# Distance between the product and the reduction in the Vector engine's attention pipeline of a gated cross-attention and MoE block

A Trainium2 kernel in raw Bass, reviewed for correctness before it was run.

## The reference

~~~python
import numpy as np
import jax
import jax.numpy as jnp
def _softmax(x, axis=-1):
    return jax.nn.softmax(x, axis=axis)
def _gelu(x):
    return jax.nn.gelu(x, approximate=True)
def _silu(x):
    return jax.nn.silu(x)
def _sigmoid(x):
    return jax.nn.sigmoid(x)
def _layernorm(x, axis=-1, eps=1e-05):
    m = jnp.mean(x, axis=axis, keepdims=True)
    v = jnp.var(x, axis=axis, keepdims=True)
    return (x - m) / jnp.sqrt(v + eps)
def _scatter_add(tgt, idx, src, axis=0):
    return tgt.at[idx].add(src)
def _segment_sum(src, seg, n):
    return jax.ops.segment_sum(src, seg, n)
kernel_name = 'mk_flamingo_gated_d1_seqx_r8_4a287d'
def setup_inputs(seed: int=0):
    np.random.seed(seed)
    _w = jnp.asarray
    def _rec_inputs():
        import jax
        import jax.numpy as jnp
        _rk = jax.random.key(seed)
        x = 0.0003765 + 1 * jax.random.normal(jax.random.fold_in(_rk, 1), (8, 128, 256), jnp.float32)
        _lenS = 128 - jax.random.randint(jax.random.fold_in(_rk, 7), (8,), 0, max(1, 128 // 4) + 1, jnp.int32)
        _lenS2 = 128 - jax.random.randint(jax.random.fold_in(_rk, 8), (8,), 0, max(1, 128 // 4) + 1, jnp.int32)
        _ctx_2048P = jax.random.normal(jax.random.fold_in(_rk, 11), (8, 16, 256), jnp.float32)
        _ctx_2048c = jax.random.dirichlet(jax.random.fold_in(_rk, 511), 0.3 * jnp.ones((16,), jnp.float32), (8, 128))
        _ctx_2048t = jnp.einsum('bsk,bkd->bsd', _ctx_2048c, _ctx_2048P)
        _ctx_2048t = _ctx_2048t * jax.lax.rsqrt(jnp.mean(jnp.square(_ctx_2048t)) + 1e-12) * 0.953939
        ctx_2048 = -0.000292821 + 1.00034 * (_ctx_2048t + 0.3 * jax.random.normal(jax.random.fold_in(_rk, 611), (8, 128, 256), jnp.float32))
        _g = jax.random.normal(jax.random.fold_in(_rk, 9001), (2, 1), jnp.float32)
        _g = jnp.sign(_g) * jnp.maximum(jnp.abs(_g), 1.0) + (_g == 0) * 1.0
        g_xattn = _g[0]
        g_ffn = _g[1]
        return (x, ctx_2048, g_xattn, g_ffn)
    x, ctx_2048, g_xattn, g_ffn = _rec_inputs()
    def _L0_xattn_setup():
        import jax, jax.numpy as jnp
        import numpy as np
        key = jax.random.key(seed)
        k1, k2, k3, k4, k5 = jax.random.split(key, 5)
        B, D_MODEL, L = (2, 128, 256)
        HEAD_DIM = 8
        H = D_MODEL // HEAD_DIM
        return {'k': jax.random.normal(k1, (B, D_MODEL, L), dtype=jnp.float32), 'v': jax.random.normal(k2, (B, D_MODEL, L), dtype=jnp.float32), 'q': jax.random.normal(k3, (B, D_MODEL, L), dtype=jnp.float32), 'ssm_kernel': jax.random.normal(k4, (H, L), dtype=jnp.float32), 'D': jax.random.normal(k5, (H,), dtype=jnp.float32), 'head_dim': HEAD_DIM}
    _L0_xattn_all = _L0_xattn_setup()
    _L0_xattn_in = {k: v for k, v in _L0_xattn_all.items() if k in ('ssm_kernel', 'D')}
    del _L0_xattn_all
    def _L0_ffn_setup():
        import math
        import jax, jax.numpy as jnp
        import numpy as np
        NUM_EXPERTS = 8
        TOP_K = 2
        CAP_FACTOR = 1.25
        D_MODEL = 256
        D_HIDDEN = 1024
        B, S = (4, 256)
        key = jax.random.key(seed)
        ks = jax.random.split(key, 6)
        x = jax.random.normal(ks[0], (B, S, D_MODEL), dtype=jnp.float32)
        gating_w = jax.random.normal(ks[1], (D_MODEL, NUM_EXPERTS), dtype=jnp.float32) * (1.0 / math.sqrt(D_MODEL))
        w1 = jax.random.normal(ks[2], (NUM_EXPERTS, D_MODEL, D_HIDDEN), dtype=jnp.float32) * (1.0 / math.sqrt(D_MODEL))
        b1 = jnp.zeros((NUM_EXPERTS, D_HIDDEN), dtype=jnp.float32)
        w2 = jax.random.normal(ks[3], (NUM_EXPERTS, D_HIDDEN, D_MODEL), dtype=jnp.float32) * (1.0 / math.sqrt(D_HIDDEN))
        b2 = jnp.zeros((NUM_EXPERTS, D_MODEL), dtype=jnp.float32)
        return {'x': x, 'gating_w': gating_w, 'w1': w1, 'b1': b1, 'w2': w2, 'b2': b2}
    _L0_ffn_all = _L0_ffn_setup()
    _L0_ffn_in = {k: v for k, v in _L0_ffn_all.items() if k in ('gating_w', 'w1', 'b1', 'w2', 'b2')}
    del _L0_ffn_all
    return {'x': x, 'ctx_2048': ctx_2048, 'g_xattn': g_xattn, 'g_ffn': g_ffn, 'L0_xattn_ssm_kernel': _L0_xattn_in['ssm_kernel'], 'L0_xattn_D': _L0_xattn_in['D'], 'L0_ffn_gating_w': _L0_ffn_in['gating_w'], 'L0_ffn_w1': _L0_ffn_in['w1'], 'L0_ffn_b1': _L0_ffn_in['b1'], 'L0_ffn_w2': _L0_ffn_in['w2'], 'L0_ffn_b2': _L0_ffn_in['b2']}
def reference(x, ctx_2048, g_xattn, g_ffn, L0_xattn_ssm_kernel, L0_xattn_D, L0_ffn_gating_w, L0_ffn_w1, L0_ffn_b1, L0_ffn_w2, L0_ffn_b2):
    import jax
    import jax.numpy as jnp
    def _L0_xattn_ref(k, v, q, ssm_kernel, D, head_dim):
        import jax, jax.numpy as jnp
        import numpy as np
        B, HD, L = k.shape
        H = HD // head_dim
        fft_size = 2 * L
        k_ = k.reshape(B, H, head_dim, L)
        v_ = v.reshape(B, H, head_dim, L)
        q_ = q.reshape(B, H, head_dim, L)
        kv = jnp.einsum('bhil,bhjl->bijhl', k_, v_)
        kv_f = jnp.fft.rfft(kv, n=fft_size)
        kernel_f = jnp.fft.rfft(ssm_kernel, n=fft_size)
        y = jnp.fft.irfft(kv_f * kernel_f, n=fft_size)[..., :L]
        out = y + kv * D[None, None, None, :, None]
        out = jnp.einsum('bijhl,bhil->bjhl', out, q_)
        out = jnp.transpose(out, (0, 2, 1, 3)).reshape(B, H * head_dim, L)
        return out.astype(k.dtype)
    def _L0_ffn_ref(x, gating_w, w1, b1, w2, b2):
        import math
        import jax, jax.numpy as jnp
        import numpy as np
        NUM_EXPERTS = 8
        TOP_K = 2
        CAP_FACTOR = 1.25
        D_MODEL = 256
        D_HIDDEN = 1024
        B, S = (4, 256)
        b, s, d = x.shape
        x_flat = x.reshape(-1, d)
        T = x_flat.shape[0]
        num_items = T * TOP_K
        capacity = int(math.ceil(num_items / NUM_EXPERTS * CAP_FACTOR))
        gates = jax.nn.softmax(x_flat @ gating_w, axis=-1)
        topk_w, topk_idx = jax.lax.top_k(gates, TOP_K)
        norm_w = topk_w / (jnp.sum(topk_w, axis=-1, keepdims=True) + 1e-08)
        flat_e = topk_idx.reshape(-1)
        flat_t = jnp.repeat(jnp.arange(T, dtype=jnp.int32), TOP_K)
        flat_w = norm_w.reshape(-1)
        onehot = (flat_e[:, None] == jnp.arange(NUM_EXPERTS)[None, :]).astype(jnp.int32)
        pos_all = jnp.cumsum(onehot, axis=0) - 1
        position = jnp.take_along_axis(pos_all, flat_e[:, None].astype(jnp.int32), axis=1)[:, 0]
        valid = position < capacity
        pos_scatter = jnp.where(valid, position, capacity)
        buf = jnp.zeros((NUM_EXPERTS, capacity, d), dtype=x.dtype)
        buf = buf.at[flat_e, pos_scatter].set(x_flat[flat_t], mode='drop')
        h = jnp.maximum(jnp.einsum('ecd,edh->ech', buf, w1) + b1[:, None, :], 0.0)
        out_e = jnp.einsum('ech,ehd->ecd', h, w2) + b2[:, None, :]
        pos_gather = jnp.minimum(position, capacity - 1)
        gathered = out_e[flat_e, pos_gather]
        w_eff = jnp.where(valid, flat_w, 0.0)
        out_flat = jnp.zeros_like(x_flat).at[flat_t].add(gathered * w_eff[:, None])
        return out_flat.reshape(b, s, d)
    x = x + jnp.tanh(g_xattn[0]) * _L0_xattn_ref(ctx_2048, ctx_2048, _layernorm(x, axis=-1), L0_xattn_ssm_kernel, L0_xattn_D, 8)
    x = x + jnp.tanh(g_ffn[0]) * _L0_ffn_ref(_layernorm(x, axis=-1), L0_ffn_gating_w, L0_ffn_w1, L0_ffn_b1, L0_ffn_w2, L0_ffn_b2)
    return x
_drawn_inputs = setup_inputs
def setup_inputs(seed=0):
    import zlib
    import numpy as np
    out = dict(_drawn_inputs(seed))
    spreads = {'L0_ffn_b1': (0.0, 0.8), 'L0_ffn_b2': (0.0, 2.0)}
    factors = {'L0_ffn_gating_w': 3.597, 'L0_ffn_w1': 3.887, 'L0_ffn_w2': 3.213}
    for name, (base, spread) in spreads.items():
        noise = np.random.default_rng([zlib.crc32(name.encode()), seed]).standard_normal(out[name].shape)
        drawn = base * np.exp(spread * noise) if base else spread * noise
        out[name] = jnp.asarray(drawn.astype(out[name].dtype))
    for name, factor in factors.items():
        out[name] = (out[name] * factor).astype(out[name].dtype)
    return out
~~~

## The kernel before

This version passed the check below.

Parts that the change does not touch are left out, as marked.

~~~python
from contextlib import ExitStack
import concourse.bass as bass
from concourse import mybir
F32 = mybir.dt.float32
F32R = mybir.dt.float32r
F16 = mybir.dt.float16
BF16 = mybir.dt.bfloat16
I32 = mybir.dt.int32
U32 = mybir.dt.uint32
ALU = mybir.AluOpType
ACT = mybir.ActivationFunctionType
AX_X = mybir.AxisListType.X
P = 128
HEAD_DIM = 8
TOP_K = 2
LN_EPS = 1e-5
NORM_EPS = 1e-8
OUT_OF_BOUNDS = 8192.0
def wait_for(engine, semaphore, value):
    if not isinstance(value, int) or value > 0:
        engine.wait_ge(semaphore, value)
def build_gated_block(nc, x, ctx, g_xattn, g_ffn, ssm_kernel, D_skip, gating_w, w1, b1, w2, b2, out):
    B, S, DM = x.shape
    H, L = ssm_kernel.shape
    E, _, HID = w1.shape
    HALVES = DM // P
    T = B * S
    CAP = -(-T * TOP_K * 5 // (E * 4))
    SLOTS = E * CAP
    TILES = SLOTS // P
    PAIRS = E // 2
    TPP = TILES // PAIRS
    CH = HID // P
    KVW = B * HEAD_DIM * HEAD_DIM
    HEAD_RING = 4
    KV_RING = 4
    SKEW = 2
    PROD_RING = 8
    SUM_LAG = 2
    HB = HEAD_DIM // 2
    HEAD_LOOPS = H // HEAD_RING
    GB = B // 2
    ENDS = 4
    EB = B // ENDS
    assert S == P and H * HEAD_DIM == P and L == DM and HALVES == 2 and KVW == 512
    assert 2 * CAP == TPP * P and TPP == 5 and CH == 8
    ROW = P + L
    skewed = nc.dram_tensor("skewed_kernels", (H, P * (ROW + 1)), F32, kind="Internal").ap()
    tokens_dram = nc.dram_tensor("tokens_dram", (T, DM), F32, kind="Internal").ap()
    PLANES = TOP_K + 1
    EARLY = TPP * (PAIRS - 1) + 3
    picks_dram = nc.dram_tensor("picks_dram", (PLANES * T, DM), F32, kind="Internal").ap()
    with ExitStack() as stack:
        def sb(name, shape, dt=F32):
            return stack.enter_context(nc.sbuf_tensor(name, shape, dt))
        def ps(name, shape, dt=F32):
            return stack.enter_context(nc.psum_tensor(name, shape, dt))
        def sem(name):
            return stack.enter_context(nc.semaphore(name))
        x_sb = sb("x_sb", [P, B, DM])
        ctx_sb = sb("ctx_sb", [P, B, DM])
        xn_sb = sb("xn_sb", [P, B, DM])
        ctxT = sb("ctxT", [P, HALVES, B, P])
        qT = sb("qT", [P, HALVES, B, P])
        attnT = sb("attnT", [P, HALVES, B, P])
        kern_sb = sb("kern_sb", [H, P + L])
        D_sb = sb("D_sb", [H, 1])
        toep = [sb(f"toep{i}", [P, L]) for i in range(HEAD_RING)]
        kv_space = sb("kv_space", [P, 2 * HALVES * KVW])
        prod_space = sb("prod_space", [P, PROD_RING // 2 * KVW])
        ident = sb("ident", [P, P])
        gate_sb = sb("gate_sb", [P, HALVES, E])
        bias_rows = sb("bias_rows", [E * (CH + HALVES), P])
        biasT = sb("biasT", [P, E * (CH + HALVES)])
        gates2 = sb("gates2", [P, 2])
        tanh2 = sb("tanh2", [P, 2])
        stats = sb("stats", [P, B, 6])
        moments = sb("moments", [P, B, 2])
        rstd = sb("rstd", [P, B])
        minus_half = sb("minus_half", [P, B])
        neg_mean = sb("neg_mean", [P, B])
        shift = sb("shift", [P, B])
        deviation = sb("deviation", [P, B])
        gate_parts = sb("gate_parts", [P, B + 1, E])
        gate_c = sb("gate_c", [P, HALVES, E])
        scaled_gate = sb("scaled_gate", [P, HALVES, E])
        NR = TOP_K * B
        POOL_HOTS = 2
        expert_iota = sb("expert_iota", [P, E])
        tile_iota = sb("tile_iota", [P, TILES])
        col_iota = sb("col_iota", [P, P], F16)
        item_id = sb("item_id", [P, B, TOP_K])
        before = sb("before", [P, P], BF16)
        ones = sb("ones", [P, P], BF16)
        logits = sb("logits", [P, B, E])
        small = sb("small", [P, 4, B])
        probs = sb("probs", [P, B, E])
        top8 = sb("top8", [P, B, 8])
        top8_at = sb("top8_at", [P, B, 8], U32)
        chosen = sb("chosen", [P, B, TOP_K])
        onehot = sb("onehot", [P, B, TOP_K, E])
        taken = sb("taken", [P, B, E], BF16)
        before_me = sb("before_me", [P, B, TOP_K, E])
        position = sb("position", [P, B, TOP_K])
        dropped = sb("dropped", [P, B, TOP_K])
        slot = sb("slot", [P, B, TOP_K])
        slot_i = sb("slot_i", [P, B, TOP_K], I32)
        slot_tile_i = sb("slot_tile_i", [P, B, TOP_K], I32)
        slot_col_i = sb("slot_col_i", [P, B, TOP_K], I32)
        slot_col = sb("slot_col", [P, B, TOP_K])
        weight = sb("weight", [P, B, TOP_K])
        last_parts = sb("last_parts", [P, B, TOP_K])
        last_weight = sb("last_weight", [P, B])
        tile_hot = sb("tile_hot", [P, NR, TILES])
        tile_ids = sb("tile_ids", [P, NR, TILES], F16)
        col_hot = sb("col_hot", [P, NR, P], F16)
        table_a = sb("table_a", [P, TILES])
        table_b = sb("table_b", [P, TILES])
        table_c = sb("table_c", [P, TILES])
        source_row = sb("source_row", [P, TILES], U32)
        half_targets = sb("half_targets", [P, 1], U32)
        target_row = sb("target_row", [P, TILES], U32)
        w_raw = [[sb(f"w{m}_raw{a}", [P, HALVES * HID]) for m in (1, 2)] for a in range(2)]
        w_hi = [[sb(f"w{m}_hi{a}", [P, HALVES * HID], F32R) for m in (1, 2)] for a in range(2)]
        w_lo = [[sb(f"w{m}_lo{a}", [P, HALVES * HID], F32R) for m in (1, 2)] for a in range(2)]
        def in_columns(t, width, n):
            return [t[:, i * width:(i + 1) * width] for i in range(n)]
        kv = [t.rearrange("p (k c) -> p k c", k=HALVES)
              for t in in_columns(kv_space[:], HALVES * KVW, 2) + in_columns(w_raw[1][0][:], HALVES * KVW, 2)]
        prod = (in_columns(prod_space[:], KVW, PROD_RING // 2)
                + in_columns(w_raw[1][1][:], KVW, PROD_RING // 2))
        gathered = ctxT[:].rearrange("p k b c -> p (k b c)")[:, 0:TPP * DM].rearrange("p (t d) -> p t d", t=TPP)
        in_hi = [sb(f"in_hi{a}", [P, HALVES, CAP], F32R) for a in range(2)]
        in_lo = [sb(f"in_lo{a}", [P, HALVES, CAP], F32R) for a in range(2)]
        hid = [sb(f"hid{i}", [P, CAP]) for i in range(2)]
        ones_f = hid[0][:, 0:P]
        scaled_ident = hid[1][:, 0:P]
        HR = 4
        hid_hi = [sb(f"hid_hi{i}", [P, CAP], F32R) for i in range(HR)]
        hid_lo = [sb(f"hid_lo{i}", [P, CAP], F32R) for i in range(HR)]
        outT = qT[:].rearrange("p k b c -> p (k b c)")[:, 0:HALVES * 2 * CAP].rearrange("p (k s) -> p k s", k=HALVES)
        rows = kv_space[:, 0:TPP * DM].rearrange("p (t d) -> p t d", t=TPP)
        zeros = sb("zeros", [P, DM])
        picks = [ctx_sb[:]] + [t[:].rearrange("p k b c -> p (k b c)").rearrange("p (b d) -> p b d", b=B)
                               for t in (attnT, ctxT)]
        bank = [ps(f"bank{i}", [P, 512]) for i in range(8)]
        conv_bank = bank[0:4]
        turn_bank = [bank[4], bank[5], bank[2], bank[3]]
        x2_bank = [bank[6], bank[7], bank[4], bank[5]]
        gate_bank = bank[0]
        pos_bank = bank[1]
        up_bank = bank[0:2]
        down_bank = [bank[2:4], bank[4:6]]
        back_bank = bank[6]
        turn_in = bank[7]
        def by_pair(t):
            return t.rearrange("p (b j i) -> p b j i", b=B, j=HEAD_DIM)
        def queries(h, half):
            return qT[:, half, :, bass.ds(HEAD_DIM * h, HEAD_DIM)].unsqueeze(2).broadcast_to(
                [P, B, HEAD_DIM, HEAD_DIM])
        QUADS = [(slice(None), slice(None), slice(0, HB), slice(0, HEAD_DIM)),
                 (slice(None), slice(None), slice(HB, HEAD_DIM), slice(HB, HEAD_DIM))]
        POOL_ITEM = 3
        POOL_LAG = 2
        kern_loaded = sem("kern_loaded")
        ctx_loaded = [sem(f"ctx_loaded{q}") for q in range(2)]
        x_loaded = [sem(f"x_loaded{q}") for q in range(2)]
        consts_loaded = sem("consts_loaded")
        kern_padded = sem("kern_padded")
        kern_in_dram = [sem(f"kern_in_dram{j}") for j in range(H // SKEW)]
        toep_loaded = [sem(f"toep_loaded{i}") for i in range(HEAD_RING)]
        w_loaded = [[sem(f"w{m}_loaded{a}") for m in (1, 2)] for a in range(2)]
        consts_made = sem("consts_made")
        dve_step = sem("dve_step")
        pool_step = sem("pool_step")
        act_step = sem("act_step")
        turned = sem("turned")
        turn_out = sem("turn_out")
        variance_ready = sem("variance_ready")
        rstd_ready = sem("rstd_ready")
        shift_ready = sem("shift_ready")
        queries_gated = sem("queries_gated")
        gate_centered = sem("gate_centered")
        old_logits_ready = sem("old_logits_ready")
        gate_scaled = sem("gate_scaled")
        q_ready = sem("q_ready")
        kv_ready = sem("kv_ready")
        kv_used = sem("kv_used")
        conv_ready = sem("conv_ready")
        conv_kept = sem("conv_kept")
        multiplied = sem("multiplied")
        pool_multiplied = sem("pool_multiplied")
        summed = sem("summed")
        x2_ready = sem("x2_ready")
        x2_kept = sem("x2_kept")
        xn_ready = [sem(f"xn_ready{q}") for q in range(2)]
        xn_stored = sem("xn_stored")
        gated = sem("gated")
        tanh_ready = sem("tanh_ready")
        shifted = sem("shifted")
        exp_ready = sem("exp_ready")
        taken_ready = sem("taken_ready")
        positions_ready = sem("positions_ready")
        slot_col_ready = sem("slot_col_ready")
        tiles_found = sem("tiles_found")
        tiles_marked = sem("tiles_marked")
        dve_hots = sem("dve_hots")
        pool_hots = sem("pool_hots")
        table_ready = sem("table_ready")
        rows_known = sem("rows_known")
        first_rows = [sem(f"first_rows{t}") for t in range(3)]
        gather_a = sem("gather_a")
        gather_b = sem("gather_b")
        in_turned = sem("in_turned")
        in_hi_ready = sem("in_hi_ready")
        in_lo_ready = sem("in_lo_ready")
        w_hi_ready = sem("w_hi_ready")
        w1_lo_ready = sem("w1_lo_ready")
        w2_lo_ready = sem("w2_lo_ready")
        up_done = sem("up_done")
        down_done = sem("down_done")
        hid_ready = sem("hid_ready")
        hid_hi_ready = sem("hid_hi_ready")
        hid_lo_ready = sem("hid_lo_ready")
        outT_ready = sem("outT_ready")
        first_half_done = sem("first_half_done")
        second_half_ready = sem("second_half_ready")
        out_turned = sem("out_turned")
        row_ready = sem("row_ready")
        scattered = sem("scattered")
        last_scattered = sem("last_scattered")
        zeroed = sem("zeroed")
        picks_zeroed = sem("picks_zeroed")
        picks_loaded = [sem(f"picks_loaded{q}") for q in range(ENDS)]
        last_loaded = [sem(f"last_loaded{q}") for q in range(ENDS)]
        first_added = sem("first_added")
        second_added = sem("second_added")
        result_ready = sem("result_ready")
        stored = sem("stored")
# ... lines 240 to 242 left out
        INPUTS_AT = (2, 6)
        SPLITS_AT = 2
        BACK_AT = 2
        PIECES = 4
        PW = HALVES * HID // PIECES
# ... lines 248 to 452 left out
        def _(pe):
# ... lines 454 to 509 left out
            NB = E * (CH + HALVES)
# ... lines 511 to 757 left out
        def _(dve):
# ... lines 759 to 796 left out
            ITEMS = HALVES * HEAD_RING
# ... lines 798 to 811 left out
            def attend(j, first, last=False):
                for k in range(ITEMS):
                    if k != POOL_ITEM:
                        multiply(j, k)
                    if k >= SUM_LAG:
                        add_up(j, k - SUM_LAG)
                    elif not first:
                        add_up(j - 1, ITEMS + k - SUM_LAG)
                    if last and k == ITEMS - 2:
                        add_up(j, ITEMS - 2)
# ... lines 822 to 982 left out
_INS = ['x', 'ctx_2048', 'g_xattn', 'g_ffn', 'L0_xattn_ssm_kernel', 'L0_xattn_D', 'L0_ffn_gating_w',
        'L0_ffn_w1', 'L0_ffn_b1', 'L0_ffn_w2', 'L0_ffn_b2']
def kernel(**inputs):
# ... lines 986 to 990 left out
    for name in _INS:
        a = np.ascontiguousarray(inputs[name])
        arrays[f"in_{name}"] = a
        args.append(nc.dram_tensor(f"in_{name}", a.shape, mybir.dt.from_np(a.dtype), kind="ExternalInput").ap())
    out = nc.dram_tensor("out", arrays["in_x"].shape, F32, kind="ExternalOutput").ap()
# ... lines 996 to 999 left out
~~~

## The change

The Vector engine multiplies convolution results by queries into a ring of eight product buffers and later reduces each product into `attnT`. `SUM_LAG` sets how many items the reduction trails the multiplication, so that neither the multiply just issued nor the slower GpSimd product of item 3 is waited for. The change raises the lag from two items to three, giving each product one more item of time. The ring has eight slots, so the longer distance fits without more memory.

~~~diff
--- before.py
+++ after.py
@@ -35,9 +35,9 @@
     HEAD_RING = 4
     KV_RING = 4
     SKEW = 2
     PROD_RING = 8
-    SUM_LAG = 2
+    SUM_LAG = 3
     HB = HEAD_DIM // 2
     HEAD_LOOPS = H // HEAD_RING
     GB = B // 2
     ENDS = 4
~~~

## The check

The check is the build for the chip, then a run in the instruction-level simulator with its race detector on. The run must end, and the outputs must be finite and agree with the reference within bounds. The ways it can end:

A. it passes
B. a data race: two accesses to the same memory (SBUF, PSUM or DRAM) that nothing orders, a PSUM bank conflict among them
C. a semaphore race: a wait that different increments can meet, or an increment or clear that is not ordered with a wait and can change what the wait sees
D. deadlock or hang: instructions wait on each other for ever, whether the build finds the cycle, the simulator stops, or the run times out
E. NaN or inf turns up in an output or on the way
F. wrong values: finite, but they differ from the reference by more than the check allows
G. a read of memory that was never written or still holds another tile's data, or an access out of bounds
H. the build refuses the kernel: no space, an operand or instruction that the hardware rules do not allow, or a check of the builder such as low-precision accumulation
I. the chip stops the program with an error

## The review, before the run

**Scale.** `ITEMS = HALVES * HEAD_RING` = 8 and `HEAD_LOOPS = H // HEAD_RING` = 4, so 32 reductions are owed, one per head and half. Each fills its own part of `attnT`.

**First trip and steady state: safe.**
- With lag 3, the first trip (`first=True`) reduces items 0 to 4 at k = 3 to 7.
- The next trip reduces items 5, 6 and 7 of `j - 1` at k = 0, 1, 2 through `add_up(j - 1, ITEMS + k - SUM_LAG)`, then its own 0 to 4.
- The order is unchanged until the last trip.

**Product ring: safe.** `PROD_RING` is 8, one slot per item. Item 7 of trip j-1 is reduced at k = 2 of trip j, and its slot is rewritten at k = 7. Item 5 is reduced at k = 0 and rewritten at k = 5. All of these are in DVE program order; the waits that guard the slots are not shown and do not change.

**GpSimd's item 3: safe.** Its reduction moves from k = 5 to k = 6 of the same trip. GpSimd's next write to that slot belongs to the following trip. Reaching k = 6 needs no products of the next trip, so no cycle with the next trip is visible. The reduction's position in the `summed` order (8j + 4) also stays put before the last trip.

**PSUM: no sign of trouble.** The multiplies keep their order. The bodies of `multiply` and `add_up` are not shown, but neither appears to use `SUM_LAG`.

**Read after write on DVE.** The Trainium skill's VectorE page says program order alone does not make a same-engine read after write safe. The pulled-forward `add_up(j, ITEMS - 2)` had one reduction between it and its multiply before, and still has one. The ordinary reductions move further from their multiplies. This is no worse.

**Last trip: the least trusted place.** The special case is written with constants:

`if last and k == ITEMS - 2: add_up(j, ITEMS - 2)`

At lag 2 the last trip runs:
- k = 2 to 5: items 0, 1, 2, 3
- k = 6: items 4 and 6
- k = 7: item 5

Seven of eight are done inside `attend`, and only item 7 is left to the code after it. Pulling 6 ahead of 5 makes sense if even items are half 0: that half is complete after 30 reductions and the transposes back can start early.

At lag 3 it runs:
- k = 3 to 5: items 0, 1, 2
- k = 6: items 3 and 6
- k = 7: item 4

Six are done, and items 5 and 7 remain. The drain after the loop must therefore grow from one reduction to two. `SUM_LAG` appears in the shown code only at its definition and in `attend`. The omitted lines are described as untouched parts, so the drain most likely is a fixed reduction of item `ITEMS - 1`. Item 5 of trip 3 is then never reduced.

**Consequence.** That item is one head of one half (head 14, half 1, if halves alternate). Its `attnT` columns stay unwritten, and `summed` ends at 31 instead of 32. The half 0 threshold of 30 would still be met with the right contents: 24 plus items 0, 1, 2, 3, 6, 4. A wait for all reductions, which the half 1 transposes into `x2_bank` need, would never be met. PE stops there and `x2_ready` stops rising. DVE then waits on PE, and layernorm, routing and the expert stage never start.

The unwritten bytes would be read only if no consumer waits for the full count. With a semaphore per reduction that is unlikely, so the stall comes before any NaN. The change passes only if the omitted drain is expressed through the lag and skips item 6.

**Numerics and space: safe.** Each reduction has the same operands, and no tile changes shape.

Chances: A 9%, B 3%, C 2%, D 74%, E 3%, F 2%, G 6%, H 1%, I 0%.

Forecast: D.

## The result

The version deadlocked.

~~~text
DeadlockException: Deadlock detected!
simulate(): machine quiescent with 75 timeline(s) still parked — deadlock:
  core 0 I-158: parked on SemWait { wait: SyncWait { sync_type: semaphore, id: 146, ant_name: Some("xn_ready0"), wait_mode: sem_ge_imm, wait_value: Some(4), wait_reg: None }, receive_overhead_ns: 0 }
  core 0 I-1990: parked on SemWait { wait: SyncWait { sync_type: semaphore, id: 131, ant_name: Some("shift_ready"), wait_mode: sem_ge_imm, wait_value: Some(1), wait_reg: None }, receive_overhead_ns: 8 }
  core 0 I-1991: parked on DeviceAcquire { device: Engine { engine: Activation, component: WAIT_STAGE }, role: OTHER, parts: DeviceParts { mask: 65535, mode: 0 } }
  core 0 I-1992: parked on DeviceAcquire { device: Engine { engine: Activation, component: WAIT_STAGE }, role: OTHER, parts: DeviceParts { mask: 65535, mode: 0 } }
  core 0 I-1993: parked on DeviceAcquire { device: Engine { engine: Activation, component: WAIT_STAGE }, role: OTHER, parts: DeviceParts { mask: 65535, mode: 0 } }
  core 0 I-1995: parked on DeviceAcquire { device: Engine { engine: Activation, component: WAIT_STAGE }, role: OTHER, parts: DeviceParts { mask: 65535, mode: 0 } }
  core 0 I-1997: parked on DeviceAcquire { device: Engine { engine: Activation, component: WAIT_STAGE }, role: OTHER, parts: DeviceParts { mask: 65535, mode: 0 } }
  core 0 I-1998: parked on DeviceAcquire { device: Engine { engine: Activation, component: WAIT_STAGE }, role: OTHER, parts: DeviceParts { mask: 65535, mode: 0 } }
  core 0 I-1999: parked on DeviceAcquire { device: Engine { engine: Activation, component: WAIT_STAGE }, role: OTHER, parts: DeviceParts { mask: 65535, mode: 0 } }
  core 0 I-2000: parked on DeviceAcquire { device: Engine { engine: Activation, component: WAIT_STAGE }, role: OTHER, parts: DeviceParts { mask: 65535, mode: 0 } }
  core 0 I-2004: parked on DeviceAcquire { device: Engine { engine: Activation, component: ISSUE_QUEUE }, role: OTHER, parts: DeviceParts { mask: 65535, mode: 0 } }
  core 0 I-2704: parked on SemWait { wait: SyncWait { sync_type: semaphore, id: 144, ant_name: Some("x2_ready"), wait_mode: sem_ge_imm, wait_value: Some(1), wait_reg: None }, receive_overhead_ns: 7 }
  core 0 I-2706: parked on DeviceAcquire { device: Engine { engine: DVE, component: WAIT_STAGE }, role: OTHER, parts: DeviceParts { mask: 65535, mode: 0 } }
  core 0 I-2708: parked on DeviceAcquire { device: Engine { engine: DVE, component: WAIT_STAGE }, role: OTHER, parts: DeviceParts { mask: 65535, mode: 0 } }
~~~

## The repair

A later version passed the same check. Against the failing version:

~~~diff
--- before.py
+++ after.py
@@ -30,19 +30,19 @@
     TILES = SLOTS // P
     PAIRS = E // 2
     TPP = TILES // PAIRS
     CH = HID // P
     KVW = B * HEAD_DIM * HEAD_DIM
     HEAD_RING = 4
     KV_RING = 4
     SKEW = 2
     PROD_RING = 8
-    SUM_LAG = 3
+    SUM_LAG = 2
     HB = HEAD_DIM // 2
     HEAD_LOOPS = H // HEAD_RING
     GB = B // 2
     ENDS = 4
     EB = B // ENDS
     assert S == P and H * HEAD_DIM == P and L == DM and HALVES == 2 and KVW == 512
     assert 2 * CAP == TPP * P and TPP == 5 and CH == 8
     ROW = P + L
     skewed = nc.dram_tensor("skewed_kernels", (H, P * (ROW + 1)), F32, kind="Internal").ap()
@@ -79,19 +79,19 @@
         rstd = sb("rstd", [P, B])
         minus_half = sb("minus_half", [P, B])
         neg_mean = sb("neg_mean", [P, B])
         shift = sb("shift", [P, B])
         deviation = sb("deviation", [P, B])
         gate_parts = sb("gate_parts", [P, B + 1, E])
         gate_c = sb("gate_c", [P, HALVES, E])
         scaled_gate = sb("scaled_gate", [P, HALVES, E])
         NR = TOP_K * B
-        POOL_HOTS = 2
+        POOL_HOTS = 3
         expert_iota = sb("expert_iota", [P, E])
         tile_iota = sb("tile_iota", [P, TILES])
         col_iota = sb("col_iota", [P, P], F16)
         item_id = sb("item_id", [P, B, TOP_K])
         before = sb("before", [P, P], BF16)
         ones = sb("ones", [P, P], BF16)
         logits = sb("logits", [P, B, E])
         small = sb("small", [P, 4, B])
         probs = sb("probs", [P, B, E])
~~~

## Which parts matter

Each of these was run through the same check:

- only the part of the repair at lines 39 to 39 (from `SUM_LAG = 3`) of the failing version: passed the check
- only the part of the repair at lines 88 to 88 (from `POOL_HOTS = 2`) of the failing version: deadlocked, as before

## Why

The fault is `SUM_LAG = 3` together with a last trip in `attend` that is written for a lag of two. The lag appears in `attend` as `if k >= SUM_LAG: add_up(j, k - SUM_LAG)`. The early reduction `if last and k == ITEMS - 2: add_up(j, ITEMS - 2)` does not mention the lag.

`ITEMS` is 8 and there are 4 trips, so 32 reductions are owed, counting trips from 0.

With a lag of 2:
- Trip 0 makes 6 reductions. Trips 1 and 2 make 8 each, for 22 in all.
- In trip 3, k = 0 and 1 finish the previous trip, giving 24.
- k = 2 to 5 reduce items 0 to 3, k = 6 reduces items 4 and 6, and k = 7 reduces item 5. The count is 31.
- Only item 7 is left for code after the loop.

With a lag of 3:
- Trip 0 makes 5 reductions, and trips 1 and 2 bring the count to 21.
- In trip 3, k = 0 to 2 finish the previous trip, giving 24.
- k = 3 to 5 reduce items 0 to 2, k = 6 reduces items 3 and 6, and k = 7 reduces item 4. The count is 30.
- Items 5 and 7 are left.

The code that finishes the tail is not printed and did not change. If it reduces one fixed item, as a lag of 2 needs, the total is 31. Item 5 of the last trip is then never reduced, and its part of `attnT` is never written.

The message agrees. DVE's lines after `attend` are not printed, but by the names its wait for `x2_ready` comes after its reductions. I-2704 is parked on `x2_ready` with wait value 1, and I-2706 and I-2708 are held in DVE's wait stage, so DVE has most likely left the attention behind. By the names `x2_bank` and `x2_ready`, the producer is PE, which must have a finished `attnT` before it can give that signal. On that reading the reductions PE needs come earlier in DVE's code than DVE's wait. A reduction that DVE never issued there cannot arrive later, so each engine stays behind the other.

The other printed waits are consistent with this. The Activation queue is held behind `shift_ready` with value 1, and another instruction waits for `xn_ready0` to reach 4. By their names and unmet values, both most likely belong to the layernorm after the attention.

The runs of parts decide which repair line matters. Restoring only `SUM_LAG = 2` passed. Changing only `POOL_HOTS = 2` to 3 deadlocked as before. `POOL_HOTS` therefore has nothing to do with this fault.

Restoring the lag is a cure of this version, since one item again remains for the tail and all 32 reductions are made. It leaves the coupling in place: a tail of one fixed item is still right for a lag of 2 only. Keeping a lag of 3 would need the code after the loop to reduce every item from `ITEMS - SUM_LAG` on, except the one already pulled forward. That repair was not run.

Three things stay open. The tail after the loop is not printed. The PE wait that is unmet is not among the printed lines of the 75 parked timelines, so neither its semaphore nor its value is known. That it waits on `summed` for a full count is inferred from the name and the arithmetic.

## On a chip

On a chip the unmet wait would also hang the kernel: the simulator reports a wait that no remaining instruction satisfies, not a rule of its own. The Trainium skill, "Debugging Trainium Hangs", names unsatisfiable semaphore waits as a cause of hangs and says that an execute which outlives its limit ends in `NRT_TIMEOUT` or status 1204; a chip run of this version is not run.

## The review in hindsight

The review was right. The deciding step was to unroll the last trip at both lags and see that "Six are done, and items 5 and 7 remain", where the older lag left only item 7. It had first noted `add_up(j, ITEMS - 2)`, which names an item by a constant while the lines beside it use `SUM_LAG`, and it then inferred that the unprinted drain reduces one fixed item.

It also placed the stop in agreement with the tool: DVE waiting on PE, layernorm never started. The tool shows a wait on `x2_ready` with value 1 and DVE instructions held behind; that PE was short of a reduction is not printed.

Two details were firmer than the evidence. "The half 0 threshold of 30 would still be met" rests on a threshold and an assignment of items to halves that no printed line gives, and no run confirms it. The remark that the bodies of `multiply` and `add_up` do not appear to use `SUM_LAG` had no line behind it. Neither changed the forecast.

## What to carry to other kernels

When a pipeline's lag is a named constant, unroll the last trip and the code after it with the new value, and count the items completed against the items owed. Look for tail lines that name an item by a fixed number: they may hold for one lag only, even if the ring has room for more. A loop whose first trip and steady state stay correct can still lose an item at the end, and the tool may then report the stall on a later semaphore, here `x2_ready`, rather than on the reduction that was never issued.
